# A change to a kernel

A Trainium2 kernel in raw Bass. Each change is traced through the code before it is run; then its result is given, and at the end why.

## The kernel

This version passes the check below. Parts that the changes do not touch are left out, as marked.

~~~python
from collections import namedtuple
from contextlib import ExitStack
import concourse.bass as bass
from concourse import mybir
from concourse.alu_op_type import AluOpType as ALU
F32 = mybir.dt.float32
F32R = mybir.dt.float32r
ACT = mybir.ActivationFunctionType
AX = mybir.AxisListType
PART = 128
BANK = 512
EPS = 1e-5
SEMAPHORES = """
    x_loaded0 x_loaded1 cols_loaded ctx_loaded wkv2_loaded0 wkv2_loaded1 wqk_loaded wv_loaded wq2_loaded wo2_loaded
    wo1_loaded rows_loaded bp_loaded keys2_stored values2_stored keys2_loaded values2_loaded wp_loaded w2_loaded
    xf_loaded0 xf_loaded1 xf_loaded2 xf_loaded3 x1_stored x2_stored y_stored
# ... lines 17 to 23 stand in the diff
"""
Semaphores = namedtuple("Semaphores", SEMAPHORES.split())
class Waits:
    def __init__(self, engine):
        self.engine, self.seen = engine, {}
    def wait_ge(self, semaphore, value):
        if self.seen.get(semaphore.name, 0) < value:
            self.engine.wait_ge(semaphore, value)
            self.seen[semaphore.name] = value
def numbered(keys):
    return {key: i + 1 for i, key in enumerate(keys)}
def block_kernel(nc, x, ctx, Wq1, Wk1, Wv1, Wo1, bo1, Wq2, Wk2, Wv2, Wo2, bo2, Wp, bp, W2, b2,
                 g1, be1, g2, be2, g3, be3, out):
    B, N, DIM = x.shape
    M, CD = ctx.shape[1:]
    INNER = Wq1.shape[1]
    DH = 64
    HEADS = INNER // DH
# ... lines 42 to 45 left out
    KT = DIM // PART
    PAIRS = HEADS // 2
    TILES = N // PART
    CHUNKS = N // BANK
    TPC = BANK // PART
    FT = FF // PART
    CREST = CD - PART
    NCH = B * CHUNKS
    GROUPS_B = PAIRS // 4
    GROUPS = B * GROUPS_B
    BC = PAIRS * CHUNKS
    NC = B * BC
    PRING = PAIRS + 1
    ARING = 3
    NT = B * TILES
    ROUNDS = NC * TILES
# ... lines 62 to 64 left out
    with stack:
# ... lines 66 to 75 left out
        cols = sb("cols", [PART, 6, KT])
# ... lines 77 to 79 left out
        hT = sb("hT", [PART, 2, KT, N], F32R)
# ... lines 81 to 86 left out
        rs1 = sb("rs1", [PART, TILES])
# ... lines 88 to 94 left out
        (oT, pT, vT, acc, qk1, sums, qk0, shift, maxima, raw_qk, wqk, raw_v, wv, wo1) = overlay(
# ... lines 96 to 104 left out
            ("raw_qk", [2, KT, PART], F32),
            ("wqk", [2, 2, 2, KT, PART], F32R),
            ("raw_v", [KT, BANK], F32),
            ("wv", [2, KT, BANK], F32R),
            ("wo1", [PAIRS, DIM], F32))
        qk = (qk0, qk1)
        (wkv2, wq2, wq2T, _, keys2, kv2, wo2, ctx_sb, ctxT) = overlay(
            ("wkv2", [2, 2, INNER], F32),
            ("wq2", [KT, INNER], F32),
            ("wq2T", [PAIRS, DIM], F32),
            ("oT_last", [N], F32),
            ("keys2", [B, KT, INNER], F32),
            ("kv2", [2, PAIRS, B * M], F32),
            ("wo2", [PAIRS, DIM], F32),
            ("ctx_sb", [2, CD], F32),
            ("ctxT", [2, B, M], F32))
        (values2,) = overlay(("values2", [B // 2, PAIRS, 2, DIM], F32))
        QF = 2 * FF // 4
        (wp0, wp1, wp2, wp3, _, crossB, valuesB_lo, turned_lo0, turned_lo1, w2, _, turned_lo2, _, valuesA, valuesA_lo, _,
         crossA, probs0, probs1, probs2, nmax2, lsum2, rsum2, _, turned0, turned1, turned2, valuesB) = overlay(
            *((f"wp{q}", [2, KT, 2, QF // 2], F32R) for q in range(4)),
            ("oT_rest", [N], F32),
            ("crossB", [2, KT, INNER], F32R),
# ... lines 128 to 136 left out
            ("crossA", [2, KT, INNER], F32R),
# ... lines 138 to 143 left out
        (wp0_in, wp1_in, wp2_in, wp3_in, _, w2_in) = overlay(
            *((f"wp{q}_in", [2, KT, 2, QF // 2], F32) for q in range(4)), ("before_w2", [9 * N], F32),
# ... lines 146 to 164 left out
        banks = {"S0a": SC[0][:, 0:BANK], "S0b": SC[0][:, BANK:], "S1a": SC[1][:, 0:BANK],
                 "S1b": SC[1][:, BANK:], "T0": FS[:, 0:BANK], "T1": FS[:, BANK:], "PV": PX[:, 0:BANK], "PJ": PX[:, BANK:]}
        keys2_dram = nc.dram_tensor("keys2_all", (PART, B, KT * INNER), F32, kind="Internal").ap()
        values2_dram = nc.dram_tensor("values2_all", (PART, B // 2, PAIRS, 2, DIM), F32, kind="Internal").ap()
        x1_dram = nc.dram_tensor("x_middle1", (B - 1, PART, TILES, DIM), F32, kind="Internal").ap()
        x2_dram = nc.dram_tensor("x_middle2", (NCH // 2, PART, TPC, DIM), F32, kind="Internal").ap()
        s = Semaphores(*(stack.enter_context(nc.semaphore(name)) for name in Semaphores._fields))
        x_loaded = (s.x_loaded0, s.x_loaded1)
        wkv2_loaded = (s.wkv2_loaded0, s.wkv2_loaded1)
        first_scored = (s.first_scored0, s.first_scored1)
        xf_loaded = (s.xf_loaded0, s.xf_loaded1, s.xf_loaded2, s.xf_loaded3)
        block = stack.enter_context(nc.Block())
        ORDER = [0, B - 1, *range(1, B - 1)]
        FORDER = [(i + NCH // 2) % NCH for i in range(NCH)]
        TURNS = [(norm, i) for norm in (1, 2, 3) for i in range(NCH)]
# ... lines 180 to 188 stand in the diff
               [(2, TILES * (b - 1) + t) for t in range(TILES) if b] + [(1, TILES * (b + 1) + t) for t in range(TILES)]]
            + [(2, TILES * (B - 2) + t) for t in range(TILES)]
            + [key for i in range(NT + 3) for key in
               [(3, i - 3)] * (i >= 3) + [(2, TILES * (B - 1) + i)] * (i < TILES)])
        root_of = numbered([(1, b) for b in range(B)] + [(2, 0), (2, B - 1), (2, B), (3, 0), (3, 1)])
        root2 = {cc: root_of[(2, 0) if ORDER[cc // CHUNKS] < B - 1 else (2, B - 1 + cc % CHUNKS)] for cc in range(NCH)}
        bias_of = numbered([(1, t) for t in range(NT)] + [(2, i) for i in range(NT)])
        qk_of = numbered((P, u) for P in range(B * PAIRS) for u in (0, 2, 1, 3))
        def rows_there(key):
            return ((s.ln_rows_a, TPC * rows_of_a[key]) if key in rows_of_a
                    else (s.ln_rows, TPC * rows_of_v[key]))
        def turned_by(key, k=KT - 1):
            return KT * turn_of[key] + k + 1
        def xf_loads(n):
            return n // 4 + (1 if n % 4 < CHUNKS else 0) - (1 if n >= NCH else 0)
        def summed_by(C):
            return C // 2 + 1 if C < NC - 2 else NC // 2 + C - (NC - 2)
        def weights_of(P):
# ... lines 207 to 214 stand in the diff
        def next_part(C, n):
            return C, n // CHUNKS, n % CHUNKS
        def passed(C, t, half, head):
            return 2 * TILES * C + 2 * (CHUNKS * t + half) + head + 1
        def next_norm(b, c):
            return (1, CHUNKS * (b + 1) + c) if b + 1 < B else (2, c)
        def slot(C):
            P, c = divmod(C, CHUNKS)
            (b, n), D = divmod(C, BC), C // (4 * CHUNKS)
            jobs = [("max", C + 1, "T1")] if C + 1 < NC else []
            between = []
            if n - BC + 4 in range(CHUNKS if b + 1 < B else 1):
                between += [("ln", next_norm(b, n - BC + 4), k) for k in range(KT)]
# ... lines 228 to 231 left out
            through = ("PV", "T0") if between and between[0][0] == "ln" else ("PV", "S0b", "S1a")
# ... lines 233 to 242 left out
        def _(e):
            need = Waits(e)
            free = dict.fromkeys(banks, ((s.const, 0),))
            def bank_free(*names):
                for name in names:
                    for semaphore, value in free[name]:
                        need.wait_ge(semaphore, value)
            def turn_half(key, k, bank):
                need.wait_ge(*rows_there(key))
                need.wait_ge(s.const, 2)
                bank_free(bank)
                for j in range(TPC):
                    last = e.transpose(banks[bank][:, j * PART:(j + 1) * PART],
                                       xn[:, j, k * PART:(k + 1) * PART], ident[:, :])
                last.then_inc(s.ln_turned, 1)
                free[bank] = ((s.hT_lo, turned_by(key, k)),)
            def turn_norm(key, through=("T0", "T1")):
                for k, bank in enumerate(through):
                    turn_half(key, k, bank)
            def normed(key):
                need.wait_ge(s.hT_hi, turned_by(key))
                need.wait_ge(s.hT_lo, turned_by(key))
            def context_turn():
                for a in range(2):
                    for k, rows_k in ((0, PART), (1, CREST)):
                        bank = f"T{k}"
                        need.wait_ge(s.ctx_loaded, 16)
# ... lines 270 to 272 left out
                                    ident[:, :]).then_inc(s.ctx_turned, 1)
                        free[bank] = ((s.ctx_copied, 2 * a + k + 1),)
            def context_product(n):
                i, p = divmod(n, PAIRS)
# ... lines 277 to 289 stand in the diff
                        bank = ("PV", "PJ")[h]
                        need.wait_ge(s.wq2_loaded, 16)
                        bank_free(bank)
                        for j in range(4):
                            p = 4 * h + j
                            last = e.transpose(banks[bank][:, j * PART:(j + 1) * PART],
                                               wq2[:, k, p * PART:(p + 1) * PART], ident[:, :])
                        last.then_inc(s.wq2_turned, 1)
# ... lines 298 to 304 stand in the diff
                        r = slice(head * DH, (head + 1) * DH)
                        last = e.matmul(banks[bank][:, k * B * M:(k + 1) * B * M], wq2T[r, p, k * PART:(k + 1) * PART],
                                        kv2[r, 0, p, :], start=True, stop=True)
                last.then_inc(s.keys2_product, 1)
                for semaphore, bank in zip((s.keys2_v, s.keys2_a), fold_banks(p)):
                    free[bank] = ((semaphore, p + 1),)
            def fold_values(n):
                half, b2 = divmod(n, B // 2)
                need.wait_ge(s.wo2_loaded, 16)
# ... lines 314 to 320 stand in the diff
                                        wo2[r, p, :], start=True, stop=True)
                last.then_inc(s.values2_product, 1)
                for semaphore, bank in zip((s.values2_v, s.values2_a), fold_banks(n + PAIRS)):
                    free[bank] = ((semaphore, n + 1),)
            def project_qk(P, u, bank="PJ"):
# ... lines 326 to 329 left out
                for i, (w, h) in enumerate(TERMS):
                    for k in range(KT):
                        last = e.matmul(banks[bank], wqk[:, P % 2, w, kind, k, :],
                                        hT[:, h, k, c * BANK:(c + 1) * BANK],
                                        start=(i == k == 0), stop=(i == 2 and k == KT - 1))
                last.then_inc(s.qk_projected, 1)
                free[bank] = ((s.split_lo, qk_of[P, u]),)
            def project_v(D, jt, bank="PJ"):
# ... lines 338 to 340 left out
                for i, (h, w) in enumerate(TERMS):
                    for k in range(KT):
                        last = e.matmul(banks[bank], hT[:, h, k, jt * PART:(jt + 1) * PART], wv[:, w, k, :],
                                        start=(i == k == 0), stop=(i == 2 and k == KT - 1))
                last.then_inc(s.v_projected, 1)
                free[bank] = ((s.v_copied, TILES * D + jt + 1),)
            def first_score(C, t, half, head):
# ... lines 348 to 352 left out
                q0, r = c * BANK + t * PART, slice(head * DH, (head + 1) * DH)
# ... lines 354 to 358 left out
                free[bank] = ((s.row_max, passed(C, t, half, head)),)
            def turn_max(C, bank):
                need.wait_ge(s.max_in, C + 1)
# ... lines 362 to 364 left out
                free[bank] = ((s.shift_in, C + 1),)
            def score(R, part, head):
                C, jt = R // TILES, R % TILES
                P, c = C // CHUNKS, C % CHUNKS
                bank, r = SC[R % 2][:, head * BANK:(head + 1) * BANK], slice(head * DH, (head + 1) * DH)
                if part < len(TERMS):
                    for u in (2 + c, jt // TPC):
                        need.wait_ge(s.split_hi, qk_of[P, u])
                        need.wait_ge(s.split_lo, qk_of[P, u])
                    if part == 0:
                        bank_free(f"S{R % 2}" + "ab"[head])
                    h, w = TERMS[part]
                    queries, keys = slice(c * BANK, (c + 1) * BANK), slice(jt * PART, (jt + 1) * PART)
                    e.matmul(bank, qk[P % 2][r, 2 + h, keys], qk[P % 2][r, w, queries], start=(part == 0), stop=False)
                else:
# ... lines 380 to 382 left out
                    free[f"S{R % 2}" + "ab"[head]] = ((s.exponential, R + 1),)
            def attend(R):
# ... lines 385 to 388 left out
                bank = "S0a" if C + 1 < NC else "PV"
# ... lines 390 to 396 left out
                if jt == TILES - 1:
                    free[bank] = ((s.oT_written, C + 1),)
            def sum_keys(C, bank="PJ"):
# ... lines 400 to 406 left out
                free[bank] = ((s.sum_copied, C + 1),)
            def sum_two(C, bank):
# ... lines 409 to 417 left out
                free[bank] = ((s.sum_copied, C + 2),)
            def out1(b, t, bank="PJ"):
# ... lines 420 to 426 left out
                free[bank] = ((s.x1_added, TILES * b + t + 1),)
            def whole_array(jobs):
                for job in jobs:
# ... lines 430 to 437 left out
                    else:
                        turn_half(*job[1:])
            def score2(i):
                j, half_n = i // TILES, i // TPC % 2
                for half in range(2):
                    bank = f"S{i % 2}" + "ab"[half]
                    normed((2, i // TPC))
                    need.wait_ge(s.keys2_hi, KT * (j + 1))
                    if j:
                        need.wait_ge(s.keys2_lo, KT * j)
                    else:
                        need.wait_ge(s.keys2_lo_v, KT)
                    bank_free(bank)
                    for n, (h, w) in enumerate(TERMS):
                        for k in range(KT):
                            last = e.matmul(banks[bank], hT[:, h, k, i % TILES * PART:(i % TILES + 1) * PART],
                                            keys_hl[j % 2][:, w, k, half * BANK:(half + 1) * BANK],
                                            start=(n == k == 0), stop=(n == 2 and k == KT - 1))
                    last.then_inc(s.scored2, 1)
                free[f"S{i % 2}a"] = ((s.exp2_first, i + 1),)
                free[f"S{i % 2}b"] = ((s.soft_sub, i + 1),)
            def turn2(i):
                for half in range(2):
# ... lines 461 to 468 left out
                    free[bank] = ((s.p2T_v, 2 * i + half + 1),)
            def out2(i):
# ... lines 471 to 483 left out
                free[bank] = ((s.x2_added, i + 1),)
            def ffn_up(c, f):
                i = c * FT + f
                q, o = f * 4 // FT, f % (FT // 4) * PART
                for which, bank in ((1, ("S0a", "S1a")[f % 2]), (0, ("S0b", "S1b")[f % 2])):
# ... lines 489 to 491 left out
                    for term, (w, h) in enumerate(TERMS):
                        for k in range(KT):
                            last = e.matmul(banks[bank], wp[q][:, w, k, which, o:o + PART],
                                            hT[:, h, k, (c % 2) * BANK:(c % 2 + 1) * BANK],
                                            start=(term == k == 0), stop=(term == 2 and k == KT - 1))
                    last.then_inc(s.up_product, 1)
                    free[bank] = ((s.gelu if which else s.gated, i + 1),)
            def ffn_down(c, j):
# ... lines 500 to 508 left out
                last.then_inc(s.down_product, 1)
                free[bank] = ((s.y_added, TPC * c + j + 1),)
            context_turn()
# ... lines 512 to 521 stand in the diff
                fold_values(n)
            for i in range(0, TILES, 2):
                for o in range(2):
                    for head in range(2):
# ... lines 526 to 528 left out
            turn_max(0, "T1")
            project_qk(1, 0, "S1a")
            project_qk(1, 2, "S1b")
            for C in range(NC):
                for jt in range(TILES):
                    for part in range(len(TERMS) + 1):
                        for head in range(2):
                            score(TILES * C + jt, part, head)
                    if C + 1 < NC:
                        for head in range(2):
                            first_score(*next_part(C + 1, jt), head)
                if C == NC - 1:
                    sum_keys(C - 1, "T0")
                elif C and C % 2 == 0:
                    sum_two(C - 2, "T0")
# ... lines 544 to 546 left out
            for i in range(NT + 3):
# ... lines 548 to 553 left out
                if i % TPC in (2, 3) and i // TPC + 1 < NCH:
                    turn_half((2, i // TPC + 1), i % TPC - 2, ("PJ", "PV")[i % 2])
# ... lines 556 to 559 left out
                if i == 1:
                    sum_keys(NC - 1, "T0")
                if i == NT:
                    turn_norm((3, 0), ("S0a", "S0b"))
            for c in range(NCH + 1):
                for f in range(FT):
                    if c < NCH:
                        ffn_up(c, f)
                    if f == 5 and c + 1 < NCH:
                        turn_norm((3, c + 1))
# ... lines 570 to 572 left out
        def _(e):
            need = Waits(e)
            def ln_stats(src, mv_of, key):
                n, slot = stat_of[key], key[1] % TILES
                need.wait_ge(s.ln_agg, n - TILES if n > TILES else 0)
                e.bn_stats(stats[:, slot, :], src).then_inc(s.ln_stats, 1)
                need.wait_ge(s.ln_stats, n)
                e.bn_aggr(mv_of, stats[:, slot, :]).then_inc(s.ln_agg, 1)
            def stats1(b, t):
                need.wait_ge(x_loaded[b % 2], 16 * (b // 2 + 1))
                ln_stats(xres[:, b % 2, t, :], mv1[:, t, :], (1, TILES * b + t))
            def ln_inverse(rs, root):
                need.wait_ge(s.ln_root, root_of[root])
                e.reciprocal(rs, sd[:, 0:rs.shape[-1]]).then_inc(s.ln_rstd, 1)
            def negate_means(mv, b):
                need.wait_ge(s.ln_turned, KT * CHUNKS * b)
                e.tensor_scalar(negmean[:, :], mv, -1.0, None, ALU.mult).then_inc(s.ln_negated, 1)
            def ln_rows(key, root, src, mv, rs, slots=range(TPC)):
                need.wait_ge(s.ln_rstd, root)
                need.wait_ge(s.ln_turned, KT * turn_of[key])
                for j in slots:
                    e.tensor_scalar(xn[:, j, :], src(j), mv[:, j, 0:1], rs[:, j:j + 1],
                                    ALU.subtract, ALU.mult).then_inc(s.ln_rows, 1)
            def norm1(i):
                t0 = i * TPC
                ln_rows((1, i), root_of[1, 0], lambda j: xres[:, 0, t0 + j, :], mv1[:, t0:t0 + TPC], rs1[:, t0:t0 + TPC])
            def norm2(i, slots):
                t0 = TILES * ORDER[i // CHUNKS] + TPC * (i % CHUNKS)
                need.wait_ge(xf_loaded[i % 4], 16 * xf_loads(i))
                ln_rows((2, i), root2[i], lambda j: xf[:, i % 4, j, :], mv2[:, t0:t0 + TPC], rs2[:, t0:t0 + TPC], slots)
            def norm3(i, slots=range(TPC)):
                t0 = TPC * FORDER[i]
                need.wait_ge(xf_loaded[i % 4], 16 * xf_loads(NCH + i))
                ln_rows((3, i), root_of[3, int(t0 >= NT - TILES)], lambda j: xf[:, i % 4, j, :], mv3[:, t0:t0 + TPC],
                        rs3[:, t0:t0 + TPC], slots)
            def turn_half(key, k, bank):
                hi, lo = (hT[:, w, k, key[1] % 2 * BANK:(key[1] % 2 + 1) * BANK] for w in range(2))
                need.wait_ge(s.hT_hi, turned_by(key, k))
                if (key, k) in full_v:
                    need.wait_ge(s.cols_loaded, 96)
                    which = key[0] - 1
                    e.tensor_scalar(banks[bank], banks[bank], cols[:, 2 * which, k:k + 1],
                                    cols[:, 2 * which + 1, k:k + 1], ALU.mult, ALU.add).then_inc(s.hT_full_v, 1)
                    need.wait_ge(s.hT_full_v, full_v[key, k])
                else:
                    need.wait_ge(s.hT_full, full_a[key, k])
                e.tensor_tensor(lo, banks[bank], hi.bitcast(F32), ALU.subtract).then_inc(s.hT_lo, 1)
            def turn_norm(key, through=("T0", "T1")):
                for k, bank in enumerate(through):
                    turn_half(key, k, bank)
            def context_turn():
                bpt = PART // M
                for a in range(2):
                    for k, rows_k in ((0, PART), (1, CREST)):
                        need.wait_ge(s.ctx_turned, 2 * a + k + 1)
# ... lines 628 to 638 stand in the diff
                e.tensor_scalar(keys2[:, :, :, p * PART:p * PART + DH],
                                banks[fold_banks(p)[0]].rearrange("p (k b m) -> p b k m", k=KT, b=B), SCALE, None, ALU.mult
                                ).then_inc(s.keys2_v, 1)
            def fold_values(n):
# ... lines 643 to 645 left out
                e.tensor_copy(values2[:, b2, 2 * half:2 * half + 2, 0, :],
                              banks[fold_banks(n + PAIRS)[0]].rearrange("p (o n) -> p o n", o=2)).then_inc(s.values2_v, 1)
            def split_qk(P, u, bank="PJ"):
                kind, c = (1 if u < 2 else 0), u % 2
                span = slice(c * BANK, (c + 1) * BANK)
                need.wait_ge(s.split_hi, qk_of[P, u])
                hi, lo = (qk[P % 2][:, 2 * kind + w, span] for w in range(2))
                e.scalar_tensor_tensor(lo, banks[bank], SCALE if kind == 0 else 1.0, hi.bitcast(F32),
                                       ALU.mult, ALU.subtract).then_inc(s.split_lo, 1)
            def row_max(C, t, half, head):
                need.wait_ge(first_scored[head], TILES * C + CHUNKS * t + half + 1)
                need.wait_ge(s.max_in, C)
                e.tensor_reduce(nmax[:, head, t, half:half + 1], banks[PASS_BANKS[head][half]], AX.X, ALU.max,
                                negate=True).then_inc(s.row_max, 1)
            def gather_max(C):
                need.wait_ge(s.row_max, passed(C, TPC - 1, CHUNKS - 1, 1))
                need.wait_ge(s.max_turned, C)
                need.wait_ge(s.const, 8)
                e.tensor_reduce(maxima[:, :].rearrange("p (h n) -> p h n", h=2)[:, :, 0:TPC], nmax[:, :, :, :], AX.X,
                                ALU.min).then_inc(s.max_in, 1)
# ... lines 666 to 672 left out
            def invert_sums(C, halves=(0, 1)):
                part = slice(halves[0] * BANK // 2, (halves[-1] + 1) * BANK // 2)
                need.wait_ge(s.sum_copied, C + 1)
                e.reciprocal(sums[:, C % 2, part], sums[:, C % 2, part]).then_inc(s.sum_inverse, len(halves))
            def out1(b, t, bank="PJ"):
# ... lines 678 to 682 left out
                ln_stats(xres[:, b % 2, t, :], mv2[:, TILES * b + t, :], (2, TILES * b + t))
            def whole_array(jobs):
                for job in jobs:
# ... lines 686 to 691 left out
                    elif job[0] == "ln":
                        turn_half(*job[1:])
            def split_keys(k, half):
                hi, lo = (keys_hl[0][:, w, k, half * BANK:(half + 1) * BANK] for w in range(2))
                need.wait_ge(s.keys2_hi, k + 1)
                last = e.tensor_tensor(lo, lo.bitcast(F32), hi.bitcast(F32), ALU.subtract)
                if half:
                    last.then_inc(s.keys2_lo_v, 1)
# ... lines 700 to 706 left out
            def exponential2(i):
# ... lines 708 to 715 left out
                if i % TPC in (2, 3) and i // TPC + 1 < NCH:
                    turn_half((2, i // TPC + 1), i % TPC - 2, ("PJ", "PV")[i % 2])
                need.wait_ge(s.soft_max, i + 1)
                need.wait_ge(s.turned2, 2 * (i - 2) if i >= 3 else 0)
                need.wait_ge(s.max_turned, NC)
                e.tensor_tensor(P3[:, HB:], s3[:, HB:], nm[:, HB:].unsqueeze(2).to_broadcast([PART, HB, M]), ALU.add
                                ).then_inc(s.soft_sub, 1)
            def turn2(i):
                need.wait_ge(s.attended, ROUNDS)
                need.wait_ge(s.summed, summed_by(NC - 1))
                need.wait_ge(s.out2_product, max(i - 2, 0))
                for half in range(2):
                    hi, lo = (part[:, 4 * half:4 * half + 4, :].rearrange("p j n -> p (j n)") for part in turned[i % 3])
                    need.wait_ge(s.p2T_a, 2 * i + half + 1)
                    e.tensor_tensor(lo, banks[f"T{half}"], hi.bitcast(F32), ALU.subtract).then_inc(s.p2T_v, 1)
            def out2(i):
# ... lines 732 to 737 left out
                ln_stats(rows_of, mv3[:, i, :], (3, i))
# ... lines 739 to 752 left out
                need.wait_ge(s.down_product, TPC * c + j + 1)
                need.wait_ge(s.bias3_added, c + 1)
                e.tensor_tensor(xf[:, c % 4, j, :], banks[("PV", "PJ")[j % 2]][:, 0:DIM], xf[:, c % 4, j, :],
                                ALU.add).then_inc(s.y_added, 1)
# ... lines 757 to 775 stand in the diff
                fold_values(n)
            for i in range(TILES):
                for head in range(2):
                    row_max(*next_part(0, i), head)
            gather_max(0)
            make_shift(0, "T1")
            split_qk(1, 0, "S1a")
            split_qk(1, 2, "S1b")
            for C in range(NC):
                b, n = divmod(C, BC)
                if C + 1 < NC:
                    for i in range(TILES):
                        for head in range(2):
# ... lines 789 to 800 stand in the diff
                if n == BC - 6:
                    if b + 1 < B:
                        ln_inverse(rs1[:, :], (1, b + 1))
                        negate_means(mv1[:, :, 0], b + 1)
                    else:
                        ln_inverse(rs2[:, 0:NT - TILES], (2, 0))
                        negate_means(mv2[:, TILES * ORDER[0]:TILES * (ORDER[0] + 1), 0], b + 1)
                if C == NC - 1:
                    split_keys(1, 1)
                    invert_sums(C - 1)
                whole_array(slot(C))
            for i in range(NT + 3):
# ... lines 813 to 824 left out
                if i in (1, 2):
                    invert_sums(NC - 1, (i - 1,))
                if i in (TPC + 1, 2 * TPC + 1):
                    c = i // TPC + 1
                    ln_inverse(rs2[:, NT - TILES + i - TPC - 1:NT - TILES + i - 1], (2, B - 3 + c))
# ... lines 830 to 832 left out
                if i == NT - 4:
                    ln_inverse(rs3[:, 0:NT - TILES], (3, 0))
                if i in (NT - 2, NT - 1):
                    norm3(0, (2 * (i - NT + 2), 2 * (i - NT + 2) + 1))
                if i == NT:
                    turn_norm((3, 0), ("S0a", "S0b"))
            ln_inverse(rs3[:, NT - TILES:], (3, 1))
            for c in range(NCH + 1):
                for f in range(FT):
# ... lines 842 to 845 left out
                    if f == 5 and c + 1 < NCH:
                        turn_norm((3, c + 1))
# ... lines 848 to 850 left out
        def _(e):
            need = Waits(e)
            def ln_root(var, root, stat):
                need.wait_ge(s.ln_agg, stat_of[stat])
                need.wait_ge(s.const, 3)
                need.wait_ge(s.ln_rstd, root_of[root] - 1)
                e.activation(sd[:, 0:var.shape[-1]], var, ACT.Sqrt, bias=eps[:, 0:1]).then_inc(s.ln_root, 1)
            def norm_rows(key, src, rs, t0):
                need.wait_ge(s.ln_negated, root_of[key[0], key[1] // CHUNKS] - 1 if key[0] == 1 else B)
                need.wait_ge(s.ln_rstd, root_of[key[0], key[1] // CHUNKS])
                need.wait_ge(s.ln_turned, KT * turn_of[key])
# ... lines 862 to 869 left out
            def norm1(i):
                b, t0 = i // CHUNKS, i % CHUNKS * TPC
                norm_rows((1, i), lambda j: xres[:, b % 2, t0 + j, :], rs1, t0)
# ... lines 873 to 891 left out
            def turn_half(key, k, bank):
                which, c = key[0] - 1, key[1] % 2
                g, b = cols[:, 2 * which, k:k + 1], cols[:, 2 * which + 1, k:k + 1]
                need.wait_ge(s.ln_turned, turned_by(key, k))
                need.wait_ge(s.cols_loaded, 96)
                hT_free(key)
                e.activation(hT[:, 0, k, c * BANK:(c + 1) * BANK], banks[bank], ACT.Identity, bias=b, scale=g
                             ).then_inc(s.hT_hi, 1)
                if (key, k) in full_a:
                    need.wait_ge(s.hT_hi, turned_by(key, k))
                    e.activation(banks[bank], banks[bank], ACT.Identity, bias=b, scale=g).then_inc(s.hT_full, 1)
            def turn_norm(key, through=("T0", "T1")):
# ... lines 904 to 912 stand in the diff
                        need.wait_ge(s.wq2_turned, 2 * k + h + 1)
                        e.copy(wq2T[:, 4 * h:4 * h + 4, k * PART:(k + 1) * PART],
                               banks[("PV", "PJ")[h]].rearrange("p (j n) -> p j n", j=4)).then_inc(s.wq2T_in, 1)
            def fold_keys(p):
                need.wait_ge(s.keys2_product, p + 1)
                need.wait_ge(s.ctx_product, 2 * PAIRS)
                e.activation(keys2[:, :, :, p * PART + DH:(p + 1) * PART],
                             banks[fold_banks(p)[1]].rearrange("p (k b m) -> p b k m", k=KT, b=B), ACT.Copy, scale=SCALE
                             ).then_inc(s.keys2_a, 1)
            def fold_values(n):
# ... lines 923 to 925 left out
                e.copy(values2[:, b2, 2 * half:2 * half + 2, 1, :],
# ... lines 927 to 934 left out
            def copy_v(D, jt, bank="PJ"):
# ... lines 936 to 940 left out
                e.copy(vT[:, v_slot(D, jt), :], banks[bank]).then_inc(s.v_copied, 1)
# ... lines 942 to 950 left out
            def write_oT(C):
# ... lines 952 to 957 left out
                e.copy(oT[:, P % PRING, c * BANK:(c + 1) * BANK], banks["S0a" if C + 1 < NC else "PV"]).then_inc(s.oT_written, 1)
            def copy_sums(C, bank="PJ"):
                need.wait_ge(s.summed, summed_by(C))
                need.wait_ge(s.oT_scaled, C - 1)
                e.copy(sums[:, C % 2, :], banks[bank]).then_inc(s.sum_copied, 1)
            def copy_two(C, bank):
                need.wait_ge(s.summed, summed_by(C))
                for o in range(2):
                    need.wait_ge(s.oT_scaled, max(C + o - 1, 0))
                    for r in range(4):
                        g = 2 * o + r // 2
                        last = e.copy(sums[r * DH // 2:(r + 1) * DH // 2, o, :],
                                      banks[bank][g * DH // 2:(g + 1) * DH // 2, :])
                    last.then_inc(s.sum_copied, 1)
            def whole_array(jobs):
                for job in jobs:
# ... lines 974 to 977 left out
                    elif job[0] == "ln":
                        turn_half(*job[1:])
            def split_keys(j, k):
                hi, lo = (keys_hl[j % 2][:, w, k, :] for w in range(2))
                need.wait_ge(s.keys2_loaded, 16 * (j + 1))
                e.copy(hi, lo.bitcast(F32)).then_inc(s.keys2_hi, 1)
            def split_values(j, half):
                hi, lo = (part[:, 4 * half:4 * half + 4, :] for part in values[j % 2])
# ... lines 986 to 988 left out
                e.copy(hi, lo.bitcast(F32)).then_inc(s.values2_hi, 1)
            def exponential2(i):
# ... lines 991 to 996 left out
                need.wait_ge(s.max_turned, NC)
# ... lines 998 to 1004 left out
            def turn2(i):
                need.wait_ge(s.out2_product, max(i - 2, 0))
                for half in range(2):
                    need.wait_ge(s.turned2, 2 * i + half + 1)
                    e.copy(turned[i % 3][0][:, 4 * half:4 * half + 4, :].rearrange("p j n -> p (j n)"),
                           banks[f"T{half}"]).then_inc(s.p2T_a, 1)
            def ffn_up(c, f):
# ... lines 1012 to 1020 left out
                e.copy(uT[c % 2][:, 0, f, :], u_full[:, i % 3, :]).then_inc(s.u_hi, 1)
            def fetch_table(function, n):
                need.wait_ge(s.const, 3)
                e.activation(fetched[:, n:n + 1], eps[:, 0:1], function)
            fetch_table(ACT.Sqrt, 0)
            for n in range(2 * PAIRS):
                context_product(n)
# ... lines 1028 to 1037 stand in the diff
                fold_values(n)
            for i in range(TILES):
                copy_v(0, i, ("S0a", "S0b", "S1a", "S1b")[i % 4])
                if i == 1:
# ... lines 1042 to 1044 left out
            for C in range(NC):
                b, n = divmod(C, BC)
                norm_chunk = norm1 if b + 1 < B else norm2
# ... lines 1048 to 1057 left out
                if C == NC - 2:
                    for k in range(KT):
                        split_keys(0, k)
                if C == NC - 1:
                    copy_sums(C - 1, "T0")
                elif C and C % 2 == 0:
                    copy_two(C - 2, "T0")
                write_oT(C)
                whole_array(slot(C))
            for i in range(NT + 3):
                if 0 <= i - 2 < NT:
                    turn2(i - 2)
                if i % TPC in (2, 3) and i // TPC + 1 < NCH:
                    turn_half((2, i // TPC + 1), i % TPC - 2, ("PJ", "PV")[i % 2])
                if i < NT:
                    exponential2(i)
                if i == 1:
                    copy_sums(NC - 1, "T0")
# ... lines 1076 to 1080 left out
                if i % TILES in (3, 4) and i // TILES + 1 < B:
                    split_keys(i // TILES + 1, i % TILES - 3)
                if i == NT - 4:
                    ln_root(mv3[:, 0:NT - TILES, 1], (3, 0), (3, NT - TILES - 1))
                if i == NT:
                    turn_norm((3, 0), ("S0a", "S0b"))
            ln_root(mv3[:, NT - TILES:, 1], (3, 1), (3, NT - 1))
            for c in range(NCH + 1):
                for f in range(FT):
                    if c < NCH:
                        ffn_up(c, f)
                    if f == 5 and c + 1 < NCH:
                        turn_norm((3, c + 1))
        @block.gpsimd
        def _(e):
# ... lines 1096 to 1100 left out
            def split_wqk(P):
                flat = "p i k n -> p (i k n)"
                need.wait_ge(s.wqk_loaded, 32 * (P + 1))
# ... lines 1104 to 1106 left out
            def split_wv(D):
                flat = "p k n -> p (k n)"
                need.wait_ge(s.wv_loaded, 16 * (D + 1))
# ... lines 1110 to 1139 left out
            def scale_oT(C):
                there = oT[:, C // CHUNKS % PRING, C % CHUNKS * BANK:(C % CHUNKS + 1) * BANK]
                need.wait_ge(s.sum_inverse, 2 * (C + 1))
                need.wait_ge(s.oT_written, C + 1)
                e.tensor_tensor(there, there, sums[:, C % 2, :], ALU.mult).then_inc(s.oT_scaled, 1)
            def scale2(i):
                P3 = probs[i % 3][:, :].rearrange("p (h m) -> p h m", h=HEADS)
                need.wait_ge(s.soft_inverse, i + 1)
                e.tensor_tensor(P3, P3, rsum2[:, i % 2, :].unsqueeze(2).to_broadcast([PART, HEADS, M]), ALU.mult
                                ).then_inc(s.scaled2, 1)
            def split_keys(j, k, half):
                hi, lo = (keys_hl[j % 2][:, w, k, half * BANK:(half + 1) * BANK] for w in range(2))
                need.wait_ge(s.keys2_hi, KT * j + k + 1)
                last = e.tensor_tensor(lo, lo.bitcast(F32), hi.bitcast(F32), ALU.subtract)
                if half:
                    last.then_inc(s.keys2_lo, 1)
            def split_values(j, half):
                hi, lo = (part[:, 4 * half:4 * half + 4, :] for part in values[j % 2])
                need.wait_ge(s.values2_hi, 2 * j + half + 1)
                e.tensor_tensor(lo, lo.bitcast(F32), hi.bitcast(F32), ALU.subtract).then_inc(s.values2_lo, 1)
            def split_ffn(n):
# ... lines 1161 to 1163 left out
                if n % 2:
                    part = slice(q * f4, (q + 1) * f4)
                    split_weights(w2_in[:, 1, part], w2[:, 0, part], w2[:, 1, part], s.ffn_split, n)
# ... lines 1167 to 1189 left out
            for C in range(NC):
# ... lines 1191 to 1199 left out
                for jt in range(1, TILES):
                    add_probs(TILES * C + jt)
                    if C == NC - 1 and jt in (2, 4):
                        scale_oT(C - 3 + jt // 2)
            for i in range(NT + 3):
                if i == 3:
                    scale_oT(NC - 1)
# ... lines 1207 to 1214 left out
                if i % TILES in (4, 5) and i // TILES + 1 < B:
                    split_keys(i // TILES + 1, i % TILES - 4, 0)
                    split_keys(i // TILES + 1, i % TILES - 4, 1)
# ... lines 1218 to 1222 left out
        def _(e):
# ... lines 1224 to 1226 left out
            def load_wqk(P):
                need.wait_ge(s.wqk_split, 2 * P)
                for i, w in enumerate((Wq1, Wk1)):
                    e.dma_start(raw_qk[:, i], w.rearrange("(k p) n -> p k n", p=PART)[:, :, weights_of(P)]
                                ).then_inc(s.wqk_loaded, 16)
            def load_wv(D):
                c = D % GROUPS_B * BANK
                need.wait_ge(s.wv_split, 2 * D)
                e.dma_start(raw_v[:, :, :], Wv1.rearrange("(k p) n -> p k n", p=PART)[:, :, c:c + BANK]
                            ).then_inc(s.wv_loaded, 16)
# ... lines 1237 to 1240 left out
            def load_values2(j):
# ... lines 1242 to 1244 left out
                for head in range(2):
                    e.dma_start(values[j % 2][1][head * DH:(head + 1) * DH, :, :].bitcast(F32),
                                values2_dram[half * M:(half + 1) * M, b2, :, head, :]).then_inc(s.values2_loaded, 16)
            def load_x1(i):
                b = ORDER[i // CHUNKS]
                need.wait_ge(s.x1_stored, 16 * (B - 1))
                e.dma_start(xf[:, i % 4], x1_dram[b, :, i % CHUNKS * TPC:(i % CHUNKS + 1) * TPC, :]
                            ).then_inc(xf_loaded[i % 4], 16)
# ... lines 1253 to 1260 stand in the diff
            load_wqk(0)
            for i, v in enumerate((g1, be1, g2, be2, g3, be3)):
                e.dma_start(cols[:, i, :], v.rearrange("(k p) -> p k", p=PART),
                            allow_slow_non_contiguous=True).then_inc(s.cols_loaded, 16)
            e.dma_start(wo2[:, :, :], Wo2.rearrange("(q p) n -> p q n", p=PART)).then_inc(s.wo2_loaded, 16)
# ... lines 1266 to 1274 left out
            need.wait_ge(s.keys2_v, PAIRS)
            e.dma_start(keys2_dram, keys2[:, :, :, :].rearrange("p b k n -> p b (k n)")).then_inc(s.keys2_stored, 16)
            need.wait_ge(s.values2_a, PAIRS // 2 * (B // 2))
            need.wait_ge(s.values2_v, PAIRS // 2 * (B // 2))
            e.dma_start(values2_dram, values2[:, :, :, :, :]).then_inc(s.values2_stored, 16)
            load_x(1)
            for P in range(B * PAIRS):
# ... lines 1282 to 1286 left out
                if P % PAIRS == 1 and b:
# ... lines 1288 to 1290 left out
                    need.wait_ge(s.ln_agg, stat_of[2, TILES * b - 1])
# ... lines 1292 to 1299 left out
            need.wait_ge(s.max_turned, NC)
            load_values2(0)
            need.wait_ge(s.attended, ROUNDS)
            need.wait_ge(s.probs_added, (TILES - 1) * NC)
# ... lines 1304 to 1312 left out
            for i in range(NCH // 2):
# ... lines 1314 to 1322 left out
                need.wait_ge(s.ln_agg, stat_of[3, TPC * (i + 1) - 1])
                load_x1(i + NCH // 2)
            for i in range(NCH):
                b, t0 = ORDER[FORDER[i] // CHUNKS], FORDER[i] % CHUNKS * TPC
                pieces = [slice(0, TPC)] if i + 1 < NCH else [slice(j, j + 1) for j in range(TPC)]
                for part in pieces:
                    need.wait_ge(s.y_added, TPC * i + part.stop)
                    e.dma_start(out[b, (t0 + part.start) * PART:(t0 + part.stop) * PART, :].rearrange(
                        "(t p) d -> p t d", p=PART), xf[:, i % 4, part]).then_inc(s.y_stored, 16)
# ... lines 1332 to 1357 left out
~~~

## The check

Each version is built for the chip and then run in the instruction-level simulator with its race detector on. The run must end, and the outputs must be finite and agree with the reference within bounds. A version can fail by a data race, a semaphore race, a deadlock, NaN or inf, wrong values, a read of memory that it has not written, or a refusal by the build. The simulator fills memory that was never written with NaN and refuses most reads of bytes that still belong to an earlier tile.

## Change 1, to the kernel above

~~~diff
--- before.py
+++ after.py
@@ -17,7 +17,7 @@
     const mask_made padded wqk_split wv_split ffn_split probs_added bias_added bias3_added scaled2 keys2_lo
     ctx_turned ctx_product wq2_turned keys2_product values2_product ln_turned qk_projected v_projected first_scored0 first_scored1
     max_turned scored attended summed out1_product scored2 turned2 out2_product up_product down_product
-    ctx_copied kv2_v keys2_v values2_v ln_stats ln_agg ln_rstd ln_rows ln_negated hT_full_v hT_lo split_lo row_max max_in
+    ctx_copied keys2_v values2_v ln_stats ln_agg ln_rstd ln_rows ln_negated hT_full_v hT_lo split_lo row_max max_in
     sum_inverse oT_scaled x1_added x2_added soft_max soft_sub soft_sum soft_inverse p2T_v gated u_lo y_added
     ln_root ln_centred ln_rows_a hT_hi hT_full kv2_a wq2T_in keys2_a values2_a split_hi v_copied shift_in exponential oT_written sum_copied
     keys2_hi keys2_lo_v exp2_first exp2 p2T_a gelu u_hi values2_hi values2_lo
@@ -180,9 +180,10 @@
         turn_of = {key: i for i, key in enumerate(TURNS)}
         ROWS_A = [(norm, i) for norm, i in TURNS if norm == 1 and i >= CHUNKS or norm == 2 and i < CHUNKS]
         rows_of_a, rows_of_v = numbered(ROWS_A), numbered(key for key in TURNS if key not in ROWS_A)
-        full_a = numbered((key, k) for key in TURNS for k in range(KT) if k == 0 and (key not in ROWS_A or key[1] % 2))
-        full_v = numbered((key, k) for key in TURNS for k in range(KT)
-                          if not (k == 0 and (key not in ROWS_A or key[1] % 2)))
+        def full_by_a(key, k):
+            return key[0] == 1 and key[1] < CHUNKS or k == 0 and (key not in ROWS_A or key[1] % 2)
+        full_a = numbered((key, k) for key in TURNS for k in range(KT) if full_by_a(key, k))
+        full_v = numbered((key, k) for key in TURNS for k in range(KT) if not full_by_a(key, k))
         stat_of = numbered(
             [(1, t) for t in range(TILES)]
             + [key for b in range(B - 1) for key in
@@ -207,8 +208,6 @@
             c = (P % PAIRS) * PART
             return slice(c, c + PART)
         CTX_BANKS = ("S0a", "S0b", "S1a", "S1b", "PV", "PJ")
-        def ctx_there(n):
-            return (s.kv2_a if n % 2 else s.kv2_v), n // 2 + 1
         def fold_banks(n):
             return CTX_BANKS[2 * n % 6], CTX_BANKS[2 * n % 6 + 1]
         PASS_BANKS = (("T0", "T1"), ("PV", "PJ"))
@@ -277,13 +276,13 @@
                 bank = CTX_BANKS[n % 6]
                 need.wait_ge(s.ctx_copied, 4)
                 need.wait_ge(s.padded, 2)
-                need.wait_ge(wkv2_loaded[i], 32)
+                need.wait_ge(wkv2_loaded[i], 32 if p < PAIRS // 2 else 64)
                 bank_free(bank)
                 for k in range(2):
                     last = e.matmul(banks[bank][:, 0:B * M], wkv2[:, i, k, p * PART:(p + 1) * PART], ctxT[:, k, :, :],
                                     start=(k == 0), stop=(k == 1))
                 last.then_inc(s.ctx_product, 1)
-                free[bank] = (ctx_there(n),)
+                free[bank] = ((s.kv2_a, n + 1),)
             def turn_wq2():
                 for k in range(KT):
                     for h in range(PAIRS // 4):
@@ -298,7 +297,7 @@
                         free[bank] = ((s.wq2T_in, 2 * k + h + 1),)
             def fold_keys(p):
                 need.wait_ge(s.wq2T_in, 4)
-                need.wait_ge(*ctx_there(p))
+                need.wait_ge(s.kv2_a, p + 1)
                 bank_free(*fold_banks(p))
                 for k in range(KT):
                     for head, bank in enumerate(fold_banks(p)):
@@ -314,7 +313,7 @@
                 bank_free(*fold_banks(n + PAIRS))
                 for o in range(2):
                     p = 2 * half + o
-                    need.wait_ge(*ctx_there(PAIRS + p))
+                    need.wait_ge(s.kv2_a, PAIRS + p + 1)
                     for head, bank in enumerate(fold_banks(n + PAIRS)):
                         r = slice(head * DH, (head + 1) * DH)
                         last = e.matmul(banks[bank][:, o * DIM:(o + 1) * DIM], kv2[r, 1, p, b2 * PART:(b2 + 1) * PART],
@@ -512,10 +511,11 @@
             for n in range(2 * PAIRS):
                 context_product(n)
             turn_wq2()
-            for c in range(CHUNKS):
-                turn_norm((1, c))
-                for p in range(PAIRS // 2):
-                    fold_keys(PAIRS // 2 * c + p)
+            turn_norm((1, 0))
+            for p in range(PAIRS):
+                fold_keys(p)
+                if p == 2:
+                    turn_norm((1, 1))
             for u, bank in zip((0, 2, 1, 3), CTX_BANKS):
                 project_qk(0, u, bank)
             for n in range(PAIRS // 2 * (B // 2)):
@@ -628,11 +628,6 @@
                         e.tensor_copy(ctxT[0:rows_k, k, a * bpt:(a + 1) * bpt, :],
                                       banks[f"T{k}"][0:rows_k, 0:PART].rearrange("p (b m) -> p b m", b=bpt)
                                       ).then_inc(s.ctx_copied, 1)
-            def context_product(n):
-                if n % 2 == 0:
-                    need.wait_ge(s.ctx_product, n + 1)
-                    e.tensor_copy(kv2[:, n // PAIRS, n % PAIRS, :], banks[CTX_BANKS[n % 6]][:, 0:B * M]
-                                  ).then_inc(s.kv2_v, 1)
             def fold_keys(p):
                 need.wait_ge(s.keys2_product, p + 1)
                 need.wait_ge(s.ctx_product, 2 * PAIRS)
@@ -757,19 +752,16 @@
             e.memset(wkv2[CREST:PART, :, 1, :], 0.0).then_inc(s.padded, 1)
             e.memset(ctxT[CREST:PART, 1, :, :], 0.0).then_inc(s.padded, 1)
             context_turn()
-            for n in range(2 * PAIRS):
-                context_product(n)
-                if 2 <= n < 2 + TILES:
-                    stats1(0, n - 2)
-                if n == TILES + 3:
-                    ln_inverse(rs1[:, :], (1, 0))
-                    norm1(0)
-            for c in range(CHUNKS):
-                turn_norm((1, c))
-                if c == 0:
-                    norm1(1)
-                for p in range(PAIRS // 2):
-                    fold_keys(PAIRS // 2 * c + p)
+            for t in range(TILES):
+                stats1(0, t)
+            ln_inverse(rs1[:, :], (1, 0))
+            norm1(0)
+            norm1(1)
+            turn_norm((1, 0))
+            for p in range(PAIRS):
+                fold_keys(p)
+                if p in (2, 3):
+                    turn_half((1, 1), p - 2, ("T0", "T1")[p - 2])
             for u, bank in zip((0, 2, 1, 3), CTX_BANKS):
                 split_qk(0, u, bank)
             for n in range(PAIRS // 2 * (B // 2)):
@@ -789,12 +781,11 @@
                             row_max(*next_part(C + 1, i), head)
                     gather_max(C + 1)
                 if C == NC - 1:
+                    split_keys(0, 0)
                     split_keys(0, 1)
                     split_keys(1, 0)
                 if C >= 2:
                     invert_sums(C - 2)
-                if C == NC - 2:
-                    split_keys(0, 0)
                 if b + 1 < B and 5 <= n < 5 + TILES // 2:
                     stats1(b + 1, 2 * (n - 5))
                     stats1(b + 1, 2 * (n - 5) + 1)
@@ -904,9 +895,8 @@
                 for k, bank in enumerate(through):
                     turn_half(key, k, bank)
             def context_product(n):
-                if n % 2:
-                    need.wait_ge(s.ctx_product, n + 1)
-                    e.copy(kv2[:, n // PAIRS, n % PAIRS, :], banks[CTX_BANKS[n % 6]][:, 0:B * M]).then_inc(s.kv2_a, 1)
+                need.wait_ge(s.ctx_product, n + 1)
+                e.copy(kv2[:, n // PAIRS, n % PAIRS, :], banks[CTX_BANKS[n % 6]][:, 0:B * M]).then_inc(s.kv2_a, 1)
             def turn_wq2():
                 for k in range(KT):
                     for h in range(PAIRS // 4):
@@ -1028,10 +1018,11 @@
                 if n == TILES + 1:
                     ln_root(mv1[:, :, 1], (1, 0), (1, TILES - 1))
             turn_wq2()
-            for c in range(CHUNKS):
-                turn_norm((1, c))
-                for p in range(PAIRS // 2):
-                    fold_keys(PAIRS // 2 * c + p)
+            turn_norm((1, 0))
+            for p in range(PAIRS):
+                fold_keys(p)
+                if p in (2, 3):
+                    turn_half((1, 1), p - 2, ("T0", "T1")[p - 2])
             for u, bank in zip((0, 2, 1, 3), CTX_BANKS):
                 split_qk(0, u, bank)
             for n in range(PAIRS // 2 * (B // 2)):
@@ -1253,8 +1244,9 @@
             e.dma_start(ctx_sb[:, :, :], ctx.rearrange("b m c -> (b m) c").rearrange("(a p) c -> p a c", p=PART)
                         ).then_inc(s.ctx_loaded, 16)
             for i, w in enumerate((Wk2, Wv2)):
-                e.dma_start(wkv2[:, i, 0], w[0:PART]).then_inc(wkv2_loaded[i], 16)
-                e.dma_start(wkv2[0:CREST, i, 1], w[PART:CD]).then_inc(wkv2_loaded[i], 16)
+                for half in (slice(0, INNER // 2), slice(INNER // 2, INNER)):
+                    e.dma_start(wkv2[:, i, 0, half], w[0:PART, half]).then_inc(wkv2_loaded[i], 16)
+                    e.dma_start(wkv2[0:CREST, i, 1, half], w[PART:CD, half]).then_inc(wkv2_loaded[i], 16)
                 if i == 0:
                     load_x(0)
             e.dma_start(wq2[:, :, :], Wq2.rearrange("(k p) n -> p k n", p=PART)).then_inc(s.wq2_loaded, 16)
~~~

### Trace

1. The diff, in its order.
- Semaphores: `kv2_v` goes.
- `full_by_a` replaces the two comprehensions. It sends the in-place PSUM affine of norm 1, chunks below `CHUNKS`, both k, to the scalar engine. It touches `hT_full`, `hT_full_v` and T0/T1.
- `ctx_there` goes. Its readers now wait on `kv2_a` with n + 1, p + 1 and PAIRS + p + 1.
- Tensor `context_product` waits on `wkv2_loaded[i]` for 32 (p < PAIRS // 2) or 64.
- Tensor, vector and scalar main sequences: `turn_norm((1, 0))`, then all folds with the (1, 1) turn placed among them.
- Vector `context_product` is removed. `stats1`, `ln_inverse`, `norm1(0)` and `norm1(1)` run in a row.
- Vector `split_keys(0, 0)` moves from C == NC - 2 to NC - 1.
- Scalar `context_product` copies every n.
- The sync queue loads each `wkv2[:, i]` in four DMAs instead of two, all on `wkv2_loaded[i]`.

2. Removed name. `kv2_v` was incremented in vector `context_product` and waited on through `ctx_there`; both are gone. The uses of `ctx_there` in `free[bank]`, `fold_keys` and `fold_values` are all replaced. The printed lines hold no other use.

3. The kv2 counts. Banks, slices and weights use 8 pairs: INNER matches a keys row of two 512-wide halves. The scalar engine runs `for n in range(2 * PAIRS)`, so n = 0..15, and each copy increments `kv2_a` by 1.
- After n the count is n + 1, as in `free[bank] = ((s.kv2_a, n + 1),)`.
- Key fold p reads `kv2[r, 0, p, :]`, written at n = p, count p + 1.
- Value fold p reads `kv2[r, 1, p, ...]`, written at n = 8 + p, count 9 + p, equal to PAIRS + p + 1.
- The increments all come from one strict FIFO engine. This closes.

4. Bank reuse. At n = 6 bank S0a is used again, and `bank_free` waits for `kv2_a` ≥ 1, the copy of n = 0. Scalar copy 0 waits only for `ctx_product` ≥ 1. PV and PJ were last used by n = 10 and 11, so `turn_wq2` waits for 11 and 12. The scalar engine reaches these without waiting for `turn_wq2`. No cycle arises.

5. Does `ln_root` inside the scalar loop block it? At n == TILES + 1 it waits for `ln_agg` at stat (1, TILES - 1). The vector engine reaches those stats after `context_turn()` with only the x load to wait for. `ln_inverse` then waits for `ln_root`, which does not depend on later vector work. Closed.

6. Does `norm1(1)` before `turn_norm((1, 0))` on the vector engine deadlock? Its `ln_rows` waits for `ln_turned` ≥ KT * 1 = 2. The tensor engine increments this twice in `turn_norm((1, 0))`, which needs `norm1(0)`'s rows (earlier on the same vector queue) and T0/T1 free (`ctx_copied`, earlier too). The preceding `turn_wq2` needs only scalar copies. So 2 is reached and xn is rewritten only after its reads finish. No cycle.

7. The affine on the scalar engine. Since `TURNS` starts (1,0), (1,1), `full_a` numbers (1,0)k0, k1, (1,1)k0, k1 as 1, 2, 3, 4. The scalar trips are hi write, wait on own `hT_hi`, in-place affine with `hT_full` + 1, for each in that order. The vector branch waits `need.wait_ge(s.hT_full, full_a[key, k])` before its subtraction, so the two engines do not touch one bank together. `full_a` and `full_v` use complementary conditions, and vector increments occur only for its own set. Scalar PSUM reads and fp32 writes are legal. Closed.

8. The moved turn. Tensor: folds 0, 1, 2, then T0 and T1 of (1, 1), then fold 3.
- T0 needs `hT_lo` ≥ 1 and T1 needs 2, both made by `turn_norm((1, 0))` on the vector engine before any fold.
- Vector and scalar: fold 2, k = 0 turn, fold 3, k = 1 turn. Fold 3 takes S0a and S0b, freed by fold 0 (`keys2_v` and `keys2_a` ≥ 1).
- The tensor engine has issued both turns before fold 3, so neither consumer waits on something behind itself. Closed.

9. The `split_keys(0, 0)` move. It waits for `keys2_hi` ≥ 1. The scalar engine makes both k at C == NC - 2. The function increments `keys2_lo_v` only for half 1, and its calls at NC - 1 are now (0,0), (0,1), (1,0), then (1,1). Half 0 of each k precedes half 1 on the vector queue. The count reaches KT and `score2` waits for KT. Finishing order within the vector engine follows strict FIFO. Closed.

10. The wkv2 loads. For i = 0 the sync queue issues, with no wait among them:
- A: `wkv2[:, 0, 0, half0]`, + 16
- B: `wkv2[0:CREST, 0, 1, half0]`, + 16
- C: `wkv2[:, 0, 0, half1]`, + 16
- D: `wkv2[0:CREST, 0, 1, half1]`, + 16
All four increment `wkv2_loaded[0]`, for a total of 64. Only after them comes `load_x(0)`.
The consumer at n = 0..3 has `need.wait_ge(wkv2_loaded[i], 32 if p < PAIRS // 2 else 64)`, so it waits for 32 while as many as 64 increments are in flight. Before, two DMAs carried 32 in all and the wait was for the full total.

11. Can 32 be met by the wrong increments? The Trainium skill's page "DMA: Bandwidth & Descriptors" says completion is not FIFO per issuing engine, and that two DMAs in flight on one semaphore let a later one's early engine completions fill the count of an earlier one. It adds that HWDGE with k < 16 engines writes the remaining 16 − k at once. B and D cover CREST partitions, C covers 128.
Example: A has posted 14, B 8, C 10: the sum is 32, yet A and B are unfinished. The matmul for p = 0 then reads `wkv2[:, 0, k, 0:128]`, partly unwritten.

12. Does another wait close it? Before the matmul stand only `ctx_copied` ≥ 4, `padded` ≥ 2 and the bank. `ctx_copied` traces to `ctx_loaded` (an earlier, different DMA) and `padded` to memsets. Neither says anything about A or B. The sync queue does not wait between the halves. The same pattern recurs at i = 1 for n = 8..11. For p ≥ 4 the wait is for 64, the full total, which is sound. So the wait for 32 is left open.

13. Compare other partial-looking counts. `wqk_loaded` at 32 * (P + 1) is guarded by `need.wait_ge(s.wqk_split, 2 * P)` before the next pair is issued. `cols_loaded` at 96 is the full 6 × 16. x loads alternate semaphores by b % 2. The new wait has neither a gate nor a full total.

14. Weighing. Arithmetic, bank order and queue order hold. The fault is the wait for 32 on a semaphore that four ungated DMAs increment, so different increments can meet it. It exists on every schedule as an unordered wait and is the first tensor wait on weights. The unordered read of `wkv2` is its consequence, so a report as a data race, or as a read of unwritten bytes, is the second possibility. The forecast is a semaphore race at the first `context_product`.

Verdict before the run: it fails with a semaphore race (chance of passing: 6 in 100).

### Result

The version failed with a semaphore race.

~~~text
SemaphoreRace: PE (I-63) waits for semaphore $104 wkv2_loaded0 >= 32, which can be met by SP (I-23874) (incremented it to 16), SP (I-23875) (incremented it to 32) and also by SP (I-23876) (incremented it to 48), SP (I-23877) (incremented it to 64): on hardware the wait may pass after either.
~~~

## Trying a fix

Step 11 found this fault: PE's `wkv2_loaded0 >= 32` counts SP's I-23874 and I-23875, while I-23876 and I-23877 carry the same semaphore to 64. Each column half needs its own semaphore, awaited at its full 32. The i = 1 loads get the same cure.

~~~diff
--- before.py
+++ after.py
@@ -13,4 +13,5 @@
 SEMAPHORES = """
     x_loaded0 x_loaded1 cols_loaded ctx_loaded wkv2_loaded0 wkv2_loaded1 wqk_loaded wv_loaded wq2_loaded wo2_loaded
+    wkv2_loaded2 wkv2_loaded3
     wo1_loaded rows_loaded bp_loaded keys2_stored values2_stored keys2_loaded values2_loaded wp_loaded w2_loaded
     xf_loaded0 xf_loaded1 xf_loaded2 xf_loaded3 x1_stored x2_stored y_stored
@@ -171,5 +172,5 @@
         s = Semaphores(*(stack.enter_context(nc.semaphore(name)) for name in Semaphores._fields))
         x_loaded = (s.x_loaded0, s.x_loaded1)
-        wkv2_loaded = (s.wkv2_loaded0, s.wkv2_loaded1)
+        wkv2_loaded = (s.wkv2_loaded0, s.wkv2_loaded1, s.wkv2_loaded2, s.wkv2_loaded3)
         first_scored = (s.first_scored0, s.first_scored1)
         xf_loaded = (s.xf_loaded0, s.xf_loaded1, s.xf_loaded2, s.xf_loaded3)
@@ -277,5 +278,5 @@
                 need.wait_ge(s.ctx_copied, 4)
                 need.wait_ge(s.padded, 2)
-                need.wait_ge(wkv2_loaded[i], 32 if p < PAIRS // 2 else 64)
+                need.wait_ge(wkv2_loaded[2 * i + p // (PAIRS // 2)], 32)
                 bank_free(bank)
                 for k in range(2):
@@ -1245,7 +1246,7 @@
                         ).then_inc(s.ctx_loaded, 16)
             for i, w in enumerate((Wk2, Wv2)):
-                for half in (slice(0, INNER // 2), slice(INNER // 2, INNER)):
-                    e.dma_start(wkv2[:, i, 0, half], w[0:PART, half]).then_inc(wkv2_loaded[i], 16)
-                    e.dma_start(wkv2[0:CREST, i, 1, half], w[PART:CD, half]).then_inc(wkv2_loaded[i], 16)
+                for h, half in enumerate((slice(0, INNER // 2), slice(INNER // 2, INNER))):
+                    e.dma_start(wkv2[:, i, 0, half], w[0:PART, half]).then_inc(wkv2_loaded[2 * i + h], 16)
+                    e.dma_start(wkv2[0:CREST, i, 1, half], w[PART:CD, half]).then_inc(wkv2_loaded[2 * i + h], 16)
                 if i == 0:
                     load_x(0)
~~~

Each of the four semaphores now receives exactly two DMAs, so 32 is its full total and covers both row blocks of the columns read. Products 0 to 15 together wait on all four. Two more names must fit the 256 semaphores on the core, of which some are reserved; with `kv2_v` gone the net growth is one. A fault in the moved turns, the scalar affine or a left-out line could still show, but the printed counts close. Chance of passing: 88 in 100.

The patched version passed the check.

The run confirms that the patched version passes the check; it was not run on a chip. The patch cures the fault: every wait on `wkv2_loaded` in `context_product` is a full total again, and no gate was added between the loads. Products of the first column half still need only that half's DMAs, so no part of the change is given up, at the price of two semaphores. The printed lines show no other place to mend.

## Why change 1 failed

Among DMA increments on one semaphore, one that a wait does not count is safe only when it is ordered after the wait or after the increments that the wait counts. The second half's increments are ordered after neither. The sync queue issues those DMAs with no wait before them, so nothing orders them after the tensor engine's wait. They are not ordered after the first half's increments either: the Trainium skill's DMA page says that completion is not FIFO per issuing engine.

In the passing kernel two DMAs fed each semaphore and the wait for 32 was its full total. A chip would be exposed as well: the matmul could read weights that have not landed. That harm is not run.

The trace in hindsight. The forecast was right. Steps 10 and 11 decided it, and step 12 ruled out another wait closing it. Step 6 is wrong in one clause: `turn_wq2` needs more than scalar copies, since it also has `need.wait_ge(s.wq2_loaded, 16)`. The printed lines put no wait before that DMA, so the step's conclusion that no cycle arises stands. Step 3's 8 pairs and the counts 1 to 4 of step 7, which take KT and CHUNKS as 2, rest partly on inference from printed shapes and calls, since the lines giving sizes are left out; the verdict needs neither. The patched version keeps the fold order, the scalar affine and the `split_keys(0, 0)` move, so the closings of steps 6 to 9 hold under the check. The data race that step 14 ranks second springs from the same wait, and the patched version does not have it. The unsound wait for `i == 1` that step 12 adds is removed by the same repair; the message names only `wkv2_loaded0`.

To carry over. When a load is split into more DMAs on one semaphore so that a consumer can start early, check every wait for increments that it does not count. Each of those must be ordered after the wait, or after the increments that the wait counts. Where neither holds, give the part its own semaphore, or make the issuing queue wait before the later DMAs so that one of the two orders holds.
